# A change to a kernel

A Trainium2 kernel in raw Bass. Each change is traced through the code before it is run; then its result is given, and at the end why.

## The inputs

The reference program's inputs, by name, type and shape:

~~~text
L0_attn_x: float32 [2, 1024, 512]
L0_attn_Wq: float32 [512, 512]
L0_attn_bq: float32 [512]
L0_attn_Wk: float32 [128, 512]
L0_attn_bk: float32 [128]
L0_attn_Wv: float32 [128, 512]
L0_attn_bv: float32 [128]
L0_attn_Wo: float32 [512, 512]
L0_attn_bo: float32 [512]
L0_ffn_gate_w: float32 [1408, 512]
L0_ffn_up_w: float32 [1408, 512]
L0_ffn_down_w: float32 [512, 1408]
L0_ffn_gate_s: float32 [1408]
L0_ffn_up_s: float32 [1408]
L0_ffn_down_s: float32 [512]
~~~

## The kernel

This version passes the check below. Parts that the changes do not touch are left out, as marked.

~~~python
import itertools
from contextlib import ExitStack
import numpy as np
import concourse.bass as bass
import concourse.mybir as mybir
F32 = mybir.dt.float32
F32R = mybir.dt.float32r
BF16 = mybir.dt.bfloat16
ALU = mybir.AluOpType
ACT = mybir.ActivationFunctionType
AX = mybir.AxisListType
B, T, D = 2, 1024, 512
NKV, HD, F = 8, 16, 1408
KT = D // 128
FI = F // 128
NG = B * NKV
LEAD = 4
NP_ = 8
QPART = (0, 1, 0)
KPART = (0, 0, 1)
KEPT = 6
NC_ = 16 * len(KPART)
class Count:
    def __init__(self, sem):
        self.sem, self.v, self.after = sem, 0, {}
    def next(self, key=None, n=1):
        self.v += n
        self.after[key] = self.v
        return self.sem, n
    def at(self, key=None):
        return self.sem, self.after.get(key, 1)
# ... lines 32 to 34 left out
    def wait_ge(self, sem, value):
        if value > self.passed.get(sem, 0):
            self.passed[sem] = value
            self.e.wait_ge(sem, value)
class Blank:
    def __getattr__(self, name):
        return lambda *a, **k: self
    def __enter__(self):
        return self
    def __exit__(self, *a):
        return False
# ... lines 46 to 52 stand in the diff
    tscr = nc.dram_tensor("tscr", [3, 512, 512], F32, kind="Internal").ap()
    rscr = nc.dram_tensor("rscr", [8, 8, 1024], F32, kind="Internal").ap()
    with ExitStack() as ctx:
        def sb(name, shape, dt=F32):
            return ctx.enter_context(nc.sbuf_tensor(name, shape, dt))
        base_wo = 32 * ((nc.sbuf_base + 31) // 32)
        wo = sb("wo", [128, KT, 512])
# ... lines 60 to 62 left out
        ds = sb("ds", [128, 512])
        bv = sb("bv", [128, 128])
        bqk = sb("bqk", [128, 5])
        gs = sb("gs", [128, FI])
        us = sb("us", [128, FI])
# ... lines 68 to 81 left out
        A = sb("A", [128, 17152])
        wqk = A[:, 0:2560].rearrange("p (m k c) -> p m k c", m=5, k=KT)
        wv = A[:, 2560:3072].rearrange("p (k c) -> p k c", k=KT)
        xT = A[:, 3072:7168].rearrange("p (h k t) -> p h k t", h=2, k=KT)
        cosT = A[:, 7168:8192]
        sinT = A[:, 8192:9216]
# ... lines 88 to 96 stand in the diff
        Bn = sb("Bn", [128, NB_])
        def at(name, off, shape, dt=F32):
            return nc.alloc_sbuf_tensor_at(name, shape, dt, offset=base + off)
        sel = at("sel", base_a - base + 4 * 14720, [128, 6, 128], F32R)
# ... lines 101 to 118 left out
        Qt, Kt = [], []
# ... lines 120 to 125 left out
        Vflat = Bn[:, o:o + 2208]
# ... lines 127 to 136 left out
        PSA = ctx.enter_context(nc.psum_tensor("PSA", [128, 4, 512], F32))
        PS2 = ctx.enter_context(nc.psum_tensor("PS2", [128, 3, 512], F32))
        PV = ctx.enter_context(nc.psum_tensor("PV", [128, 512], F32))
# ... lines 140 to 163 left out
        def bank(i):
            return PS2[:, i, :] if i < 3 else PV[:, :]
        def cols_of(i, h):
            return [t[:, 512 * h:512 * h + 512] for t in (qraw[i], qrots[i], cosT, sinT)]
# ... lines 168 to 170 left out
        def count(name):
            counts.append(Count(ctx.enter_context(nc.semaphore(name))))
            return counts[-1]
        def counts_of(name, keys):
# ... lines 175 to 181 stand in the diff
        swapped_in = counts_of("swapped_in", range(2))
        rows_in = counts_of("rows_in", range(3))
        max_in = counts_of("max_in", range(3))
        max_out = counts_of("max_out", range(2))
        num_out = counts_of("num_out", range(2))
        num_in = counts_of("num_in", range(2))
        den_in, rec_out, rec_in = count("den_in"), count("rec_out"), count("rec_in")
        x1_out = counts_of("x1_out", range(1, 4))
# ... lines 190 to 196 stand in the diff
        act_ev, act_hi, act_pick = count("act_ev"), count("act_hi"), count("act_pick")
        act_split, act_exp, act_pv = count("act_split"), count("act_exp"), count("act_pv")
# ... lines 199 to 205 stand in the diff
        pool_ms = count("pool_ms")
        pool_one, pool_cs, pool_rope = count("pool_one"), count("pool_cs"), count("pool_rope")
        pool_split, pool_xb, pool_at = count("pool_split"), count("pool_xb"), count("pool_at")
        pool_low, pool_ve, pool_add = count("pool_low"), count("pool_ve"), count("pool_add")
# ... lines 210 to 212 left out
        stream = [(n, qt, g) for n in range(NG) for qh in range(2) for qt in range(4 * qh, 4 * qh + 4)
# ... lines 214 to 227 left out
        x_at = {(part // 2, 8 * (part % 2)): (0, part) for part in range(4)}
        x_at.update({(2 + part // 2, 5 + 8 * (part % 2)): (1, part) for part in range(4)})
        ffn_at, low_at = {}, {}
        for i in range(FI):
            ffn_at.setdefault(divmod(11 * 16 + 5 + 8 * (i // 2) + 3 * (i % 2), 16), []).append(i)
            low_at.setdefault(divmod(11 * 16 + 4 + 8 * (1, 1, 2, 3, 3, 4, 4, 5, 5, 6, 7)[i], 16), []).append(i)
# ... lines 234 to 248 stand in the diff
        for c in range(4 * SPLIT):
            for p in range(len(pieces(c))):
                score_bank[c, p] = len(score_bank) % 3
        oldest = len(score_bank)
        last_ring = [oldest % 3, (oldest + 1) % 3, (oldest + 2) % 3, 4, 5]
        for i, (u, g) in enumerate(itertools.product(range(SPLIT, U), crosswise)):
# ... lines 255 to 282 left out
        def gate_bank(x, q, j):
            if x and q == 2:
                return PS2[:, score_bank[4 * U - 3 + j, 0], :]
            return PSA[:, 2 * ffn_slots(x)[q] + j, :]
        def fill_series():
            return {u: 2 for u in range(U - 8, U)}
        def steps_done(u):
# ... lines 290 to 297 stand in the diff
            def product(ps, b, m, h, k, first, last, done=None):
                if b == 0 and m in (0, 4):
                    w.wait_ge(*landed[f"wq{m}"].at())
                    w.wait_ge(*landed[f"xT{h}{k}"].at())
                    pairs = [(wqk[:, m, k, :], xT[:, h, k, :])]
                elif b == 0:
                    w.wait_ge(*pool_split.at(("x0", h, k)))
                    w.wait_ge(*pool_split.at(("w0", m)))
                    pairs = [(v[m][:, k, :], t[4 * h + k][:, :]) for v, t in ((wh0, xh0), (wl0, xh0), (wh0, xl0))]
                else:
                    w.wait_ge(*pool_split.at(("x", h)))
                    w.wait_ge(*pool_split.at(("w", m)))
                    hi, lo = xh[4 * h + k][:, :], xl[:, h, k, :]
                    pairs = [(wh[m][:, k, :], hi), (wl[m][:, k, :], hi), (wh[m][:, k, :], lo)]
                for i, (v, t) in enumerate(pairs):
                    end = i == len(pairs) - 1
                    op = e.matmul(ps, v, t, start=first and i == 0, stop=last and end)
                    if end and done:
                        op.then_inc(*done)
            def fill(i, h, *ks):
# ... lines 318 to 327 stand in the diff
                c = slice(512 * h, 512 * h + 512)
                e.matmul(ps, sel[:, m0, :], hi_r[i][:, c], start=True, stop=False)
                e.matmul(ps, sel[:, m0 + 1, :], lo_r[i][:, c], start=False, stop=True).then_inc(
                    *pe_pick.next((i, h, m0)))
            def project_half(j, h, i, ks):
                b, m = jobs[j]
                clear(bank_free[i])
                for k in ks:
                    done = pe_proj.next((b, m, h)) if k == KT - 1 else None
                    product(bank(i), b, m, h, k, k == 0, k == KT - 1, done)
                if ks[-1] == KT - 1:
                    bank_free[i] = act_ev.at((b, m, h))
            def value_rows(b, t, i):
                h = t // 4
                w.wait_ge(*landed["wv"].at())
                if b == 0:
                    for k in range(KT):
                        w.wait_ge(*landed[f"xT{h}{k}"].at())
                else:
                    w.wait_ge(*landed[f"xTb{h}"].at())
                clear(bank_free[i])
                c = slice(128 * (t % 4), 128 * (t % 4) + 128)
                for k in range(KT):
                    op = e.matmul(bank(i)[:, c], xT[:, h, k, c], wv[:, k, :], start=(k == 0), stop=(k == KT - 1))
                if t % 4 == 3:
                    op.then_inc(*pe_val.next((b, h)))
                    bank_free[i] = dve_val.at((b, h))
            def maxima_half(j):
# ... lines 356 to 358 left out
                n, qt, g = stream[k]
                s = slot_of(k)
                clear(first_half_free[s] if h == 0 and first_half_free[s] else slot_free[s])
                if h == 0:
                    if n == 0:
                        for point in first_rows[qt // 4]:
                            w.wait_ge(*point)
# ... lines 366 to 372 stand in the diff
                if h == 1:
                    op.then_inc(*pe_max.next(k))
                    slot_free[s] = dve_max[s].at(k)
                    first_half_free[s] = dve_max[s].at((k, 0)) if by_halves(k) else None
            def scores(u, g, p=0):
                n, v = divmod(u, 16)
                qh, kt = divmod(v, 8)
# ... lines 380 to 383 left out
                if n == 0:
                    for point in first_rows[qh]:
                        w.wait_ge(*point)
# ... lines 387 to 389 left out
                e.matmul(score_tile(i)[:, cols], Kt[n % 3][rows, 128 * kt:128 * kt + 128],
                         Qt[n % 3][rows, g % 2, 512 * qh + cols.start:512 * qh + cols.stop], start=True, stop=True).then_inc(
# ... lines 392 to 410 left out
            def out_project(x, b, t2, banks, frees):
                for j in range(2):
                    t = 2 * t2 + j
                    ps = banks[j]
                    clear(frees[j])
                    c = slice(128 * t, 128 * t + 128)
                    for k in range(KT):
                        if b == 0:
                            w.wait_ge(*pool_split.at(("at", k)))
                            w.wait_ge(*pool_split.at(("wo", k)))
# ... lines 421 to 427 left out
                        else:
                            w.wait_ge(*landed["wo2"].at())
# ... lines 430 to 435 left out
            def flag_sum():
# ... lines 437 to 440 left out
                e.matmul(slot_pair(s)[0:1, 0, 0:1], lowb[:, :], ones[:, :], start=True, stop=True).then_inc(*pe_flag.next())
                slot_free[s], first_half_free[s] = dve_flag.at("flag"), None
            def turn_rows(x, tb, pair):
                s = ffn_slots(x)["turn", 2 * tb + pair]
                ps = slot_pair(s)
# ... lines 446 to 448 left out
                w.wait_ge(*landed["id"].at())
# ... lines 450 to 503 left out
            def feed_forward(x):
# ... lines 505 to 541 left out
                        down(x, q - 1)
                rows = range(stays(x), 4 * FI)
                order = [(t, q) for t in range(2) for q in rows[:-1]] + [(t, 4 * FI - 1) for t in range(2)]
                for t, q in order + [(t, q) for t in (2, 3) for q in rows]:
# ... lines 546 to 600 stand in the diff
                    for h, i in enumerate(pair):
                        project_half(project_at[at_u], h, i, (0, 1, 2, 3))
                if at_u == values_at:
                    for t in range(8):
                        value_rows(1, t, pair[t // 4])
# ... lines 606 to 631 left out
            w.passed, bank_free[:], slot_free[:] = start
            with e.Else():
                feed_forward(False)
        def scalar(e):
# ... lines 636 to 647 stand in the diff
            def place(dst, src, point, key):
                w.wait_ge(*point)
                e.copy(dst, src).then_inc(*act_pick.next(key))
            def round_w(m):
                w.wait_ge(*landed[f"wq{m}"].at())
                e.copy(wh0[m][:, :, :], wqk[:, m]).then_inc(*act_split.next(("w0", m)))
            def round_x(*js):
                for j in js:
                    h, k = divmod(j, KT)
                    w.wait_ge(*landed[f"xT{h}{k}"].at())
                    e.copy(xh0[j][:, :], xT[:, h, k, :]).then_inc(*act_split.next(("x0", h, k)))
            def evacuate_raw(j, h, i):
                b, m = jobs[j]
                w.wait_ge(*pe_proj.at((b, m, h)))
                w.wait_ge(*landed["bqk"].at())
                if j < 2:
                    w.wait_ge(*parts_out[j].at((0, (4, 0)[j])))
                    w.wait_ge(*pe_pick.at(((0, 1, 0), (1, 1, 4))[j]))
                else:
                    w.wait_ge(*parts_out[j % 2].at(jobs[j - 2]))
                e.activation(qraw[j % 2][:, 512 * h:512 * h + 512], bank(i), ACT.Identity, bias=bqk[:, m:m + 1]).then_inc(
                    *act_ev.next((b, m, h)))
            def round_half(j, h):
                c = slice(512 * h, 512 * h + 512)
                w.wait_ge(*pool_rope.at((j, "rope")))
                e.copy(qrots[j % 2][:, c].bitcast(F32R), qraw[j % 2][:, c]).then_inc(*act_hi.next((j, h)))
# ... lines 674 to 681 left out
            def finish(u):
                if u % 8 == 7:
# ... lines 684 to 687 left out
                    e.copy(pvs[h % 2], PV[:, :]).then_inc(*act_pv.next(h))
            def turn_rows(x, tb, pair):
# ... lines 690 to 695 left out
                for j in range(2):
                    c0 = 256 * pair + 128 * j
                    e.copy(x1Tf[tb % 2][:, :, c0:c0 + 128],
                           PSA[:, 2 * s + j, :].rearrange("p (k c) -> p k c", k=KT)).then_inc(
# ... lines 700 to 704 left out
            def gate(x, q):
                i = q % FI
                w.wait_ge(*pe_gate.at((x, q)))
                w.wait_ge(*landed["gs"].at())
# ... lines 709 to 711 left out
                e.activation(sg[q % 2], gate_bank(x, q, 0), ACT.Silu, scale=gs[:, i:i + 1]).then_inc(
                    *act_silu.next((x, q)))
            def round_h(q):
# ... lines 715 to 723 left out
                e.copy(h_parts(q)[0][:, :], sg[q % 2]).then_inc(*act_h.next(q))
            def round_x1(tb, *ks):
                for k in ks:
                    w.wait_ge(*x1_in[tb].at())
                    hi, lo = x1Tx[tb % 2]
                    e.copy(hi[:, k, :], lo[:, k, :].bitcast(F32)).then_inc(*act_x.next(("x", tb, k)))
            def round_rows(k):
# ... lines 731 to 734 left out
                e.copy(ath1[k][:, :], AT[(4 + k) % 6]).then_inc(*act_parts.next(("rows", k)))
            def round_out(k):
                w.wait_ge(*landed["wo3"].at())
# ... lines 738 to 740 left out
                e.copy(woh1[k][:, :], wo[:, k, :]).then_inc(*act_parts.next(("out", k)))
            def feed_forward(x):
# ... lines 743 to 761 left out
                for q in range(2, 4 * FI):
# ... lines 763 to 765 left out
                    if q in (8, 9, 19, 20, 30, 31):
                        first = 2 * (q in (9, 20, 31))
                        round_x1(1 + (q >= 19) + (q >= 30), first, first + 1)
# ... lines 769 to 771 left out
                        round_rows(2)
                        round_rows(3)
                    if 12 <= q < 12 + KT:
# ... lines 775 to 807 stand in the diff
                    exponent(u, g)
                    if g == 2 and at_u in project_at:
                        for h, i in enumerate(free_banks(u)):
                            evacuate_raw(project_at[at_u], h, i)
# ... lines 812 to 823 left out
            w.passed = passed
            with e.Else():
                feed_forward(False)
# ... lines 827 to 840 stand in the diff
                e.tensor_tensor(lo_r[i][:, c], cols_of(i, h)[0], hi_r[i][:, c].bitcast(F32), ALU.subtract).then_inc(
                    *dve_lo.next((i, h)))
            def place(dst, src, point, key):
                w.wait_ge(*point)
                e.tensor_copy(dst, src).then_inc(*dve_pick.next(key))
            def add_values(b, h, i):
                w.wait_ge(*pe_val.at((b, h)))
                w.wait_ge(*landed["bv"].at())
                w.wait_ge(*pool_one.at())
                e.tensor_tensor(
                    Vp[:, b, 4 * h:4 * h + 4, :, 0:HD], bank(i).rearrange("p (t v c) -> p t v c", t=4, v=NKV),
                    bv[:, :].rearrange("p (o v c) -> p o v c", o=1, v=NKV).to_broadcast([128, 4, NKV, HD]),
                    ALU.add).then_inc(*dve_val.next((b, h)))
            def maximum(k, halves=(0, 1)):
# ... lines 855 to 857 left out
                g, qt = stream[k][2], stream[k][1]
# ... lines 859 to 861 left out
                if by_halves(k):
                    for h in halves:
                        w.wait_ge(*pe_max.at((k, 0) if h == 0 else k))
                        col = nmx[:, hh % 2, c0 + 16 * (h == 0):c0 + 16 * (h == 0) + 1]
                        e.tensor_reduce(col, slot_pair(s)[:, h, :], AX.X, ALU.max, negate=True).then_inc(
                            *dve_max[s].next((k, 0) if h == 0 else k))
                else:
                    w.wait_ge(*pe_max.at(k))
# ... lines 870 to 876 stand in the diff
                if k % 16 == 0 and k > 16 and apart(hh - 1):
# ... lines 878 to 889 stand in the diff
                w.wait_ge(*dve_ms.at(("high", hh)))
                e.tensor_tensor(msp[:, 16:32], top, msp[:, 0:16].bitcast(F32), ALU.subtract).then_inc(
                    *dve_ms.next(("low", hh)))
            def turn_max(hh):
# ... lines 894 to 896 left out
                e.transpose(mrow[:, hh % 2, :], msp[:, :].bitcast(F32)).then_inc(*dve_ms.next(("turn", hh)))
# ... lines 898 to 902 left out
            def measure_rows(src, points, key):
                for point in points + before_ln:
                    w.wait_ge(*point)
# ... lines 906 to 910 left out
            def scale_rows(rows, key, done, done_key):
                w.wait_ge(*pool_ve.at(("pow", key)))
                for j, row in enumerate(rows):
                    e.tensor_scalar(row, row, mv[:, j, 0:1], ve[:, 1, j:j + 1], ALU.subtract, ALU.mult).then_inc(
# ... lines 915 to 922 left out
            def add_rows(x, b, t2, banks):
                for j, row in enumerate(rows_of(b, t2)):
                    w.wait_ge(*pe_out.at((x, b, 2 * t2 + j)))
                    w.wait_ge(*pool_xb.at((b, 7)))
                    e.tensor_tensor(row, row, banks[j], ALU.add).then_inc(*dve_y.next((x, b, 2 * t2 + j)))
            def turn_rows(tb, pair):
                s = ffn_slots(True)["turn", 2 * tb + pair]
                w.wait_ge(*pe_score.at(64 * (NG - 1) - 1))
                for j in range(2):
# ... lines 932 to 935 left out
                    e.tensor_copy(hi, src).then_inc(*dve_x.next(("copy", tb, pair, j)))
                    w.wait_ge(*dve_x.at(("copy", tb, pair, j)))
                    e.tensor_tensor(lo, src, hi.bitcast(F32), ALU.subtract).then_inc(*dve_x.next(("turn", tb, pair)))
            def turn_blocks(b, t2, y, *points):
                w.wait_ge(*dve_x1.at((b == 1, b, t2)))
                for point in points:
                    w.wait_ge(*point)
# ... lines 943 to 945 left out
            def gate(x, q):
                i = q % FI
                w.wait_ge(*act_silu.at((x, q)))
                w.wait_ge(*landed["us"].at())
# ... lines 950 to 955 left out
                e.scalar_tensor_tensor(out=out, in0=gate_bank(x, q, 1), scalar=us[:, i:i + 1], in1=sg[q % 2],
                                       op0=ALU.mult, op1=ALU.mult).then_inc(*dve_gate.next((x, q)))
# ... lines 958 to 962 left out
            def low_h(q):
# ... lines 964 to 973 left out
                e.tensor_tensor(lo[:, :], sg[q % 2], hi[:, :].bitcast(F32), ALU.subtract).then_inc(*dve_h.next((True, q)))
# ... lines 975 to 989 left out
            def scale_down(x, tb):
# ... lines 991 to 996 left out
                for t in range(4):
                    if tb >= 1:
                        w.wait_ge(*out_out[t // 2].at((x, tb - 1)))
                    e.tensor_tensor(zz(x, t), bank(t), ds[:, :], ALU.mult).then_inc(*dve_z.next((x, "scale", tb, t)))
            def add_x1(x, tb):
                for t in range(4):
                    w.wait_ge(*dve_z.at((x, "scale", tb, t)))
                    e.tensor_tensor(zz(x, t), zz(x, t), x1[tb // 2][:, 4 * (tb % 2) + t, :], ALU.add).then_inc(
                        *dve_z.next((x, "add", tb)))
                measure_rows([zz(x, t) for t in range(4)], [dve_z.at((x, "add", tb))], (x, "z", tb))
            def last_scale(x, t):
                w.wait_ge(*pe_down.at((x, "last", t)))
                w.wait_ge(*out_out[t // 2].at((x, 2)))
                e.tensor_tensor(zz(x, t), bank(t), ds[:, :], ALU.mult).then_inc(*dve_z.next((x, "scale", 3, t)))
                if t == 3:
                    w.wait_ge(*dve_z.at((x, "scale", 3, t)))
                    e.tensor_tensor(zz(x, t), zz(x, t), x1[1][:, 4 + t, :], ALU.add).then_inc(*dve_z.next((x, "last", t)))
# ... lines 1014 to 1018 left out
            def last_rows(x, t):
                w.wait_ge(*pool_ve.at((x, "pow", t)))
                e.tensor_scalar(zz(x, t), zz(x, t), mv[:, t, 0:1], ve[:, 1, t:t + 1], ALU.subtract,
                                ALU.mult).then_inc(*dve_out.next((x, 3, t)))
            def feed_forward(x):
# ... lines 1024 to 1039 left out
                for q in range(2 if x else 0, 4 * FI):
# ... lines 1041 to 1049 left out
                    if x and q in (8, 9, 19, 20, 30, 31):
                        first = 2 * (q in (9, 20, 31))
# ... lines 1052 to 1073 left out
                w.wait_ge(*landed["ds"].at())
                for point in before_ln:
                    w.wait_ge(*point)
# ... lines 1077 to 1085 left out
                for t in range(1, 4):
                    last_rows(x, t)
            for i in range(3):
                for p in (32, 96):
# ... lines 1090 to 1101 stand in the diff
            steps = itertools.count()
# ... lines 1103 to 1110 stand in the diff
                k = next(steps)
                if at_u in norm_at or at_u in out_at or at_u == values_at:
                    maximum(k, (0,))
                    if at_u in norm_at:
# ... lines 1115 to 1138 left out
            for c, v in zip(counts, v0):
                c.v = v
            w.passed, before_ln[:] = passed, ln0
            with e.Else():
# ... lines 1143 to 1153 stand in the diff
                    *pool_split.next(("w0", m)))
            def low_x(*js):
                for j in js:
                    h, k = divmod(j, KT)
                    w.wait_ge(*act_split.at(("x0", h, k)))
                    e.tensor_tensor(xl0[j][:, :], xT[:, h, k, :], xh0[j][:, :].bitcast(F32), ALU.subtract).then_inc(
# ... lines 1160 to 1166 stand in the diff
                e.tensor_tensor(msp[:, 16:32], top, msp[:, 0:16].bitcast(F32), ALU.subtract).then_inc(
                    *pool_ms.next(("low", hh)))
            def rope(j):
                b, m = jobs[j]
                raw, qrot = qraw[j % 2], qrots[j % 2]
                w.wait_ge(*act_ev.at((b, m, 1)))
                w.wait_ge(*swapped_in[j % 2].at(j))
                for h in range(2):
                    w.wait_ge(*landed[f"cos{h}"].at())
                    w.wait_ge(*landed[f"sin{h}"].at())
                e.tensor_tensor(raw, raw, cosT, ALU.mult).then_inc(*pool_rope.next((j, "cos")))
                e.tensor_tensor(qrot, qrot, sinT, ALU.mult).then_inc(*pool_rope.next((j, "sin")))
                w.wait_ge(*pool_rope.at((j, "sin")))
                e.tensor_tensor(raw, raw, qrot, ALU.add).then_inc(*pool_rope.next((j, "rope")))
            def low_half(j, h):
                raw, qrot = (t[j % 2][:, 512 * h:512 * h + 512] for t in (qraw, qrots))
                w.wait_ge(*act_hi.at((j, h)))
                e.tensor_tensor(raw, raw, qrot, ALU.subtract).then_inc(*pool_rope.next((j, h)))
            def split(src, hi, lo, key):
                e.tensor_copy(hi, src).then_inc(*pool_split.next(("hi", key)))
                w.wait_ge(*pool_split.at(("hi", key)))
                e.tensor_tensor(lo, src, hi.bitcast(F32), ALU.subtract).then_inc(*pool_split.next(key))
            def split_x(h, u):
                w.wait_ge(*landed[f"xTb{h}"].at())
# ... lines 1191 to 1194 left out
            def split_w(m, u):
                w.wait_ge(*landed[f"wq{m}"].at())
                w.wait_ge(*(pe_first.at(((0 if m == 4 else 1), 1)) if m in (0, 4) else pe_proj.at((0, m, 1))))
# ... lines 1198 to 1206 left out
            def split_wo(k, u):
                w.wait_ge(*landed["wo"].at())
# ... lines 1209 to 1211 left out
            def add_bo(b, u):
                w.wait_ge(*landed["bo"].at())
                w.wait_ge(*pe_pv.at(u - 1))
                for t in range(8):
                    w.wait_ge(*landed[f"x{b}{t // 2}"].at())
                    e.tensor_tensor(x1[b][:, t, :], x1[b][:, t, :], bo, ALU.add).then_inc(*pool_xb.next((b, t)))
            def divide(kc):
                w.wait_ge(*rec_in.at(kc))
                w.wait_ge(*num_in[kc % 2].at(kc))
                e.tensor_tensor(AT[kc % 6], AT[kc % 6], RB, ALU.mult).then_inc(*pool_at.next(kc))
            def add_low(i, u):
                low = wf[:, i].rearrange("p j c -> p (j c)").bitcast(mybir.dt.uint16).rearrange(
                    "p (j c two) -> p j c two", j=3, two=2)
                w.wait_ge(*landed[f"wf{i}"].at())
# ... lines 1226 to 1228 left out
                for j in range(3):
# ... lines 1230 to 1233 left out
                    e.tensor_copy(lowf, low[:, j, :, 0]).then_inc(*pool_low.next(("part", i, j)))
                    w.wait_ge(*pool_low.at(("part", i, j)))
                    e.tensor_tensor(lowsum, lowsum, lowf, ALU.add).then_inc(*pool_low.next((i, j)))
            def spread_of(n, key):
                w.wait_ge(*dve_st.at(("aggr", key)))
                w.wait_ge(*dve_const.at())
                e.tensor_scalar(ve[:, 0, 0:n], mv[:, 0:n, 1], 1e-5, None, ALU.add).then_inc(*pool_ve.next(("eps", key)))
                w.wait_ge(*pool_ve.at(("eps", key)))
                e.tensor_tensor(ve[:, 1, 0:n], ve[:, 0, 0:n], half[:, 0:n], ALU.pow).then_inc(*pool_ve.next(("pow", key)))
            def last_add(x, t):
                w.wait_ge(*dve_z.at((x, "scale", 3, t)))
                e.tensor_tensor(zz(x, t), zz(x, t), x1[1][:, 4 + t, :], ALU.add).then_inc(*pool_add.next((x, "last", t)))
            def last_spread(x, t):
                w.wait_ge(*dve_st.at((x, "aggr", t)))
                e.tensor_scalar(ve[:, 0, t:t + 1], mv[:, t, 1:2], 1e-5, None, ALU.add).then_inc(
# ... lines 1249 to 1252 left out
            def feed_forward(x):
# ... lines 1254 to 1264 left out
                last_add(x, 1)
                last_spread(x, 0)
                last_add(x, 2)
                last_spread(x, 1)
# ... lines 1269 to 1292 stand in the diff
            rope(0)
            for u in range(SPLIT):
                at_u = divmod(u, 16)
                if at_u in norm_at:
# ... lines 1297 to 1303 left out
                if at_u in rope_end:
                    j, what = rope_end[at_u]
                    if what == "rope":
                        w.wait_ge(*dve_ms.at(("turn", steps_done(u) // 16 - 1)))
# ... lines 1308 to 1338 left out
        def sync(e):
            w = Once(e)
            def load(dst, src, name):
                e.dma_start(dst, src).then_inc(*landed[name].next(n=16))
# ... lines 1343 to 1352 left out
            def swap_halves(j):
                b, m = jobs[j]
                w.wait_ge(*act_ev.at((b, m, 1)))
                raw, qrot = qraw[j % 2], qrots[j % 2]
                e.dma_start(qrot[0:64, :], raw[64:128, :]).then_inc(*swapped_in[j % 2].next(j, 16))
                e.dma_start(qrot[64:128, :], raw[0:64, :]).then_inc(*swapped_in[j % 2].next(j, 16))
# ... lines 1359 to 1362 left out
            def gather(n):
# ... lines 1364 to 1371 left out
                for p in (0, 64):
                    for j in range(3):
                        e.dma_start(Kt[i][p + 16 * j:p + 16 * j + 16, :].bitcast(F32), ks[KPART[j]]).then_inc(
                            *rows_in[i].next(n, 16))
                w.wait_ge(*parts_of(b, kv // 2))
                for p in (0, 64):
                    h = h0 + p // 32
                    for j in range(3):
                        e.dma_start(Qt[i][p + 16 * j:p + 16 * j + 16, :, :].bitcast(F32), qs[QPART[j], :, h:h + 2, :]).then_inc(
# ... lines 1381 to 1432 left out
            def read_blocks(tb, *points):
# ... lines 1434 to 1437 left out
                for g in range(4):
                    dst = x1Tx[tb % 2][1][32 * g:32 * g + 32, :, :].bitcast(F32).rearrange("p k (a j) -> p k a j", j=32)
# ... lines 1440 to 1520 left out
            for u in range(SPLIT):
# ... lines 1522 to 1541 left out
                if at_u in x_at:
                    b, part = x_at[at_u]
# ... lines 1544 to 1590 left out
def select_rows():
    sel = np.zeros((128, 6, 128), np.float32)
# ... lines 1593 to 1600 left out
def kernel(**inputs):
# ... lines 1602 to 1607 left out
    bqk = np.concatenate([g["L0_attn_bq"].reshape(4, 128)[:, perm], g["L0_attn_bk"][perm][None]])
# ... lines 1609 to 1611 left out
    cos, sin = np.cos(ang).astype(np.float32), np.sin(ang).astype(np.float32)
# ... lines 1613 to 1615 left out
    arrays = {
# ... lines 1617 to 1623 left out
        "bo": rows(g["L0_attn_bo"]),
        "wf": np.stack([wgu(g["L0_ffn_gate_w"]), wgu(g["L0_ffn_up_w"]),
                        g["L0_ffn_down_w"].reshape(D, FI, 128).transpose(2, 1, 0)], 2),
        "gs": g["L0_ffn_gate_s"].reshape(FI, 128).T,
        "us": g["L0_ffn_up_s"].reshape(FI, 128).T,
        "ds": rows(g["L0_ffn_down_s"]),
# ... lines 1630 to 1636 stand in the diff
    nc = bacc.Bacc("TRN2", target_bir_lowering=False, num_devices=1)
    args = [nc.dram_tensor(k, v.shape, mybir.dt.from_np(v.dtype), kind="ExternalInput").ap()
            for k, v in arrays.items()]
# ... lines 1640 to 1643 left out
~~~

## The check

Each version is built for the chip and then run in the instruction-level simulator with its race detector on. The run must end, and the outputs must be finite and agree with the reference within bounds. A version can fail by a data race, a semaphore race, a deadlock, NaN or inf, wrong values, a read of memory that it has not written, or a refusal by the build. The simulator fills memory that was never written with NaN and refuses most reads of bytes that still belong to an earlier tile.

## Change 1, to the kernel above

~~~diff
--- before.py
+++ after.py
@@ -46,7 +46,7 @@
     def __lt__(self, other):
         return True
 def post_ln_layer(nc, xT_d, x_d, wqk_d, wv_d, bqk_d, bv_d, wo_d, bo_d, wf_d, gs_d, us_d, ds_d,
-                  cos_d, sin_d, id_d, sw_d, sel_d, out_d):
+                  cos_d, sin_d, id_d, sel_d, out_d):
     mscr = nc.dram_tensor("mscr", [2, 2, 4, 512], F32, kind="Internal").ap()
     pscr = nc.dram_tensor("pscr", [2 * 5, 2, 128, 1024], F32, kind="Internal").ap()
     vscr = nc.dram_tensor("vscr", [8, 256, 1024], F32, kind="Internal").ap()
@@ -88,9 +88,7 @@
         qraw = [A[:, 9216 + 1024 * i:10240 + 1024 * i] for i in range(2)]
         qrots = [A[:, 11264 + 1024 * i:12288 + 1024 * i] for i in range(2)]
         bo = A[:, 13312:13824]
-        swap = A[:, 13824:13952]
         sel_in = A[:, 13952:14720]
-        rcos = [A[:, 15488 + 512 * i:16000 + 512 * i] for i in range(3)]
         wf = A[:, 0:16896].rearrange("p (i j c) -> p i j c", i=FI, j=3)
         NB_ = 9216 + 512 * NP_ + 2208 + 1024 + 6144 + 1024
         base = nc.sbuf_base
@@ -175,7 +173,7 @@
             return {k: count(f"{name}{k}") for k in keys}
         landed = counts_of("l_", (
             [f"xT{h}{k}" for h in range(2) for k in range(KT)] + [f"wq{m}" for m in range(5)]
-            + ["bqk", "swap", "sel", "sin0", "cos0", "sin1", "cos1", "wv", "bv", "id", "wo", "bo", "ds", "gs", "us"]
+            + ["bqk", "sel", "sin0", "cos0", "sin1", "cos1", "wv", "bv", "id", "wo", "bo", "ds", "gs", "us"]
             + [f"x{b}{part}" for b in range(B) for part in range(4)] + ["xTb0", "xTb1"]
             + [f"wf{i}" for i in range(FI)] + ["wo2", "wo3"]))
         parts_out = counts_of("parts_out", range(2))
@@ -190,7 +188,7 @@
         x1_in = counts_of("x1_in", range(1, 4))
         out_out = counts_of("out_out", range(2))
         wr_in = {(i, p): count(f"wr_in{i}_{p}") for i in range(FI) for p in range(2)}
-        pe_first, pe_swap, pe_pick = count("pe_first"), count("pe_swap"), count("pe_pick")
+        pe_first, pe_pick = count("pe_first"), count("pe_pick")
         pe_proj, pe_val, pe_max = count("pe_proj"), count("pe_val"), count("pe_max")
         pe_score, pe_pv, pe_out = count("pe_score"), count("pe_pv"), count("pe_out")
         pe_flag, pe_turn, pe_gate, pe_down = count("pe_flag"), count("pe_turn"), count("pe_gate"), count("pe_down")
@@ -199,7 +197,7 @@
         act_silu, act_h, act_x, act_parts = count("act_silu"), count("act_h"), count("act_x"), count("act_parts")
         dve_const, dve_rope, dve_lo, dve_pick = count("dve_const"), count("dve_rope"), count("dve_lo"), count("dve_pick")
         dve_val, dve_ms, dve_rec = count("dve_val"), count("dve_ms"), count("dve_rec")
-        dve_max = counts_of("dve_max", range(2))
+        dve_max = counts_of("dve_max", range(3))
         dve_y, dve_st, dve_x1, dve_flag = count("dve_y"), count("dve_st"), count("dve_x1"), count("dve_flag")
         dve_gate, dve_h, dve_x, dve_z = count("dve_gate"), count("dve_h"), count("dve_x"), count("dve_z")
         dve_out, dve_turn, dve_parts = count("dve_out"), count("dve_turn"), count("dve_parts")
@@ -234,15 +232,23 @@
         before_flag = 508
         crosswise = (0, 2, 1, 3)
         def slot_of(k):
-            return (k + (k >= before_flag)) % 2
+            return k % 3 if k <= 20 else (k + (k >= before_flag)) % 2
         def by_halves(k):
-            return stream[k][2] < 2
+            return k >= 32 and stream[k][2] < 2
+        def last_steps(hh):
+            return sorted({slot_of(k): k for k in range(16 * hh, 16 * hh + 16)}.values())
+        def joined(hh):
+            return hh >= 2
         def apart(hh):
             return 1 <= hh < 2 * NG - 1
         def low_max(hh):
             return (pool_ms if apart(hh) else dve_ms).at(("low", hh))
+        def whole(hh):
+            if joined(hh):
+                return [dve_ms.at(("join", hh))]
+            return [dve_max[slot_of(k)].at(k) for k in last_steps(hh)]
         def slot_pair(s):
-            return PSA[:, 2 * s:2 * s + 2, :]
+            return PSA[:, 2 * s:2 * s + 2, :] if s < 2 else PS2[:, 0:2, :]
         def pieces(c):
             return [slice(0, 128), slice(128, 512)] if c % 8 == 7 and c < 4 * SPLIT else [slice(0, 512)]
         score_bank = {}
@@ -290,8 +296,8 @@
             return min(2 * LEAD + 16 + 2 * (u + 1), len(stream))
         def tensor(e):
             w = Once(e)
-            bank_free, slot_free = [None] * 6, [None] * 2
-            first_half_free = [None] * 2
+            bank_free, slot_free = [None] * 6, [None] * 3
+            first_half_free = [None] * 3
             def clear(point):
                 if point:
                     w.wait_ge(*point)
@@ -318,10 +324,6 @@
                 for k in ks:
                     done = pe_first.next((i, h)) if k == KT - 1 else None
                     product(PSA[:, 2 * i + h, :], 0, (4, 0)[i], h, k, k == 0, k == KT - 1, done)
-            def swap_pairs(i, h, ps):
-                w.wait_ge(*act_ev.at(("first", i, h)))
-                w.wait_ge(*landed["swap"].at())
-                e.matmul(ps, swap, cols_of(i, h)[0], start=True, stop=True).then_inc(*pe_swap.next((i, h)))
             def pick(i, h, m0, ps, point):
                 w.wait_ge(*point)
                 w.wait_ge(*act_pick.at("sel"))
@@ -366,7 +368,7 @@
                     else:
                         w.wait_ge(*rows_in[n % 3].at(n))
                 p = 64 * (g // 2)
-                op = e.matmul(PSA[:, 2 * s + h, :], Qt[n % 3][p:p + NC_, g % 2, 128 * qt:128 * qt + 128],
+                op = e.matmul(slot_pair(s)[:, h, :], Qt[n % 3][p:p + NC_, g % 2, 128 * qt:128 * qt + 128],
                               Kt[n % 3][p:p + NC_, 512 * h:512 * h + 512], start=True, stop=True)
                 if h == 0 and by_halves(k):
                     op.then_inc(*pe_max.next((k, 0)))
@@ -546,55 +548,42 @@
                     down_tile(x, q, t, pe_down.next((x, "last", t)) if q == 4 * FI - 1 else None)
             w.wait_ge(*pool_one.at())
             e.matmul(PV[:, :], Vflat[:, 0:128], Vflat[:, 0:512], start=True, stop=True)
+            e.matmul(PV[:, 0:256], Vflat[:, 0:128], Vflat[:, 0:256], start=True, stop=True)
             fill(0, 0, 0, 1, 2, 3)
-            fill(1, 0, 0, 1)
-            swap_pairs(0, 0, bank(0))
-            fill(1, 0, 2, 3)
-            fill(0, 1, 0, 1)
-            swap_pairs(1, 0, bank(2))
-            fill(0, 1, 2, 3)
+            fill(1, 0, 0, 1, 2, 3)
+            fill(0, 1, 0, 1, 2, 3)
+            fill(1, 1, 0)
             pick(0, 0, 0, PSA[:, 0, :], dve_lo.at((0, 0)))
-            fill(1, 1, 0)
-            swap_pairs(0, 1, bank(1))
+            fill(1, 1, 1, 2, 3)
             for a in range(2):
                 pick(1, 0, 2 + 2 * a, bank(2 * a), dve_lo.at((1, 0)))
-            fill(1, 1, 1, 2, 3)
             pick(0, 1, 0, PSA[:, 1, :], dve_lo.at((0, 1)))
-            bank_free[0:3] = [act_pick.at(("q", 0, 0)), dve_rope.at((0, 1)), dve_pick.at(("q", 0, 1))]
             first_rows = [[act_pick.at(("k", 1)), dve_pick.at(("k", 1)), act_pick.at(("q", 0, 0)), dve_pick.at(("q", 0, 1))],
                           [act_pick.at(("q", 1, 0)), act_pick.at(("q", 1, 1))]]
+            for t in range(2):
+                value_rows(0, t, 3)
             w.wait_ge(*act_pick.at(("k", 1)))
             w.wait_ge(*dve_pick.at(("k", 1)))
             w.wait_ge(*act_ev.at(("first", 1, 1)))
+            bank_free[2] = dve_pick.at(("q", 0, 1))
             halves = itertools.count()
             def advance(times):
                 for _ in range(times):
                     maxima_half(next(halves))
-            advance(4)
-            swap_pairs(1, 1, bank(3))
-            value_rows(0, 0, 0)
-            for k in range(7):
+            first_jobs = itertools.product(range(2), range(2), range(KT))
+            for k in range(8 + LEAD):
                 advance(4)
+                for t in range(3 * k + 2, 3 * k + 5) if k < 2 else ():
+                    value_rows(0, t, (3, 2)[t // 4])
                 if k == 4:
                     for a, i in ((0, 2), (1, 3)):
+                        clear(bank_free[i])
                         pick(1, 1, 2 + 2 * a, bank(i), pool_cs.at("lo"))
                         bank_free[i] = act_pick.at(("q", 1, a))
-                if k < 4:
-                    value_rows(0, 2 * k + 1, (2 * k + 1) // 4)
-                    if 2 * k + 2 < 8:
-                        value_rows(0, 2 * k + 2, (2 * k + 2) // 4)
-                else:
-                    h, k0 = divmod(2 * (k - 4), 4)
-                    project_half(0, h, (2, 3)[h], (k0, k0 + 1))
-            for k in range(LEAD):
-                advance(4)
-                if k == 0:
-                    project_half(0, 1, 3, (2, 3))
-                    project_half(1, 0, 0, (0,))
-                elif k == 1:
-                    project_half(1, 0, 0, (1, 2, 3))
-                else:
-                    project_half(1, 1, 3, ((0, 1), (2, 3))[k - 2])
+                for _ in range(0 if k in (0, 1, 4, 11) else 2):
+                    j, h, part = next(first_jobs)
+                    project_half(j, h, (3, 2)[h], (part,))
+            bank_free[0] = bank_free[1] = dve_max[2].at(20)
             def background(u):
                 at_u, pair = divmod(u, 16), free_banks(u)
                 if at_u in project_at:
@@ -636,12 +625,16 @@
             w = Once(e)
             def load(dst, src, name):
                 e.dma_start(dst, src).then_inc(*landed[name].next(n=16))
-            def evacuate(i, h):
-                w.wait_ge(*pe_first.at((i, h)))
+            def evacuate_last():
+                raw, qrot, _, _ = cols_of(1, 1)
+                w.wait_ge(*pe_first.at((1, 1)))
                 w.wait_ge(*landed["bqk"].at())
-                m = (4, 0)[i]
-                e.activation(cols_of(i, h)[0], PSA[:, 2 * i + h, :], ACT.Identity, bias=bqk[:, m:m + 1]).then_inc(
-                    *act_ev.next(("first", i, h)))
+                e.activation(raw, PSA[:, 3, :], ACT.Identity, bias=bqk[:, 0:1]).then_inc(*act_ev.next(("first", 1, 1)))
+            def swap_last():
+                raw, qrot, _, _ = cols_of(1, 1)
+                w.wait_ge(*act_ev.at(("first", 1, 1)))
+                for p in (0, 64):
+                    e.copy(qrot[64 - p:128 - p, :], raw[p:p + 64, :]).then_inc(*act_ev.next("swapped"))
             def round_first(i, h, point):
                 w.wait_ge(*point)
                 e.copy(hi_r[i][:, 512 * h:512 * h + 512], cols_of(i, h)[0]).then_inc(*act_hi.next(("first", i, h)))
@@ -775,33 +768,29 @@
                         round_out(q - 12)
             load(wqk[:, 4], wqk_d[:, 4], "wq4")
             load(bqk[:, :], bqk_d, "bqk")
-            load(swap, sw_d, "swap")
             load(sel_in.rearrange("p (m c) -> p m c", m=6), sel_d, "sel")
-            evacuate(0, 0)
+            round_x(0, 1, 2, 3)
             w.wait_ge(*landed["sel"].at())
             e.copy(sel[:, :, :], sel_in.rearrange("p (m c) -> p m c", m=6)).then_inc(*act_pick.next("sel"))
+            round_x(4, 5, 6, 7)
             round_first(0, 0, dve_rope.at((0, 0)))
-            evacuate(1, 0)
-            evacuate(0, 1)
+            round_first(1, 0, dve_rope.at((1, 0)))
+            round_w(1)
             place(Kt[0][0:NC_, 0:512], PSA[0:NC_, 0, :], pe_pick.at((0, 0, 0)), ("k", 0))
-            round_first(1, 0, dve_rope.at((1, 0)))
+            place(Kt[0][64:64 + NC_, 0:512], PSA[64:64 + NC_, 0, :], pe_pick.at((0, 0, 0)), ("k", 0))
             round_first(0, 1, dve_rope.at((0, 1)))
+            evacuate_last()
             place(Qt[0][:, 0, 0:512], bank(0), pe_pick.at((1, 0, 2)), ("q", 0, 0))
-            evacuate(1, 1)
             place(Kt[0][0:NC_, 512:1024], PSA[0:NC_, 1, :], pe_pick.at((0, 1, 0)), ("k", 1))
-            round_w(1)
-            round_x(0, 1)
-            w.wait_ge(*pe_swap.at((1, 1)))
-            e.copy(cols_of(1, 1)[1], PV[:, :]).then_inc(*act_ev.next("swapped"))
+            swap_last()
+            round_w(2)
             round_first(1, 1, pool_cs.at("rope"))
-            round_x(2, 3, 4, 5, 6, 7)
-            round_w(2)
             round_w(3)
             for a, i in ((0, 2), (1, 3)):
                 place(Qt[0][:, a, 512:1024], bank(i), pe_pick.at((1, 1, 2 + 2 * a)), ("q", 1, a))
             for j in range(2):
                 for h in range(2):
-                    evacuate_raw(j, h, ((2, 3), (0, 3))[j][h])
+                    evacuate_raw(j, h, (3, 2)[h])
             for u in range(SPLIT):
                 at_u = divmod(u, 16)
                 for g in range(4):
@@ -827,14 +816,21 @@
         def vector(e):
             w = Once(e)
             before_ln = []
-            def turn_pairs(i, h, ps, rc):
-                raw, qrot, _, sin = cols_of(i, h)
-                w.wait_ge(*pe_swap.at((i, h)))
+            def turn_pairs(i, h):
+                raw, qrot, cos, sin = cols_of(i, h)
+                ps, m = PSA[:, 2 * i + h, :], (4, 0)[i]
+                w.wait_ge(*pe_first.at((i, h)))
+                w.wait_ge(*landed["bqk"].at())
                 w.wait_ge(*landed[f"sin{h}"].at())
-                e.tensor_tensor(qrot, ps, sin, ALU.mult).then_inc(*dve_rope.next(("swap", i, h)))
-                w.wait_ge(*dve_rope.at(("swap", i, h)))
-                w.wait_ge(*pool_cs.at((i, h)))
-                e.tensor_tensor(raw, rc, qrot, ALU.add).then_inc(*dve_rope.next((i, h)))
+                w.wait_ge(*landed[f"cos{h}"].at())
+                for p in (0, 64):
+                    e.scalar_tensor_tensor(out=qrot[64 - p:128 - p, :], in0=ps[p:p + 64, :], scalar=bqk[p:p + 64, m:m + 1],
+                                           in1=sin[p:p + 64, :], op0=ALU.add, op1=ALU.mult).then_inc(
+                        *dve_rope.next(("swap", i, h)))
+                e.scalar_tensor_tensor(out=raw, in0=ps, scalar=bqk[:, m:m + 1], in1=cos, op0=ALU.add, op1=ALU.mult).then_inc(
+                    *dve_rope.next(("cos", i, h)))
+                w.wait_ge(*dve_rope.at(("cos", i, h)))
+                e.tensor_tensor(raw, raw, qrot, ALU.subtract).then_inc(*dve_rope.next((i, h)))
             def low_first(i, h):
                 c = slice(512 * h, 512 * h + 512)
                 w.wait_ge(*act_hi.at(("first", i, h)))
@@ -870,7 +866,8 @@
                     e.tensor_reduce(nmx[:, hh % 2, c0:c0 + 1], slot_pair(s), AX.XY, ALU.max, negate=True).then_inc(
                         *dve_max[s].next(k))
                 if 1 in halves and k % 16 == 15:
-                    join_max(hh)
+                    if joined(hh):
+                        join_max(hh)
                     if not apart(hh):
                         split_max(hh)
                         turn_max(hh)
@@ -878,12 +875,13 @@
                     turn_max(hh - 1)
             def join_max(hh):
                 top, rest = nmx[:, hh % 2, 0:16], nmx[:, hh % 2, 16:24]
-                for k in (16 * hh + 14, 16 * hh + 15):
+                for k in last_steps(hh):
                     w.wait_ge(*dve_max[slot_of(k)].at(k))
                 e.tensor_tensor(top[:, 0:8], top[:, 0:8], rest, ALU.min).then_inc(*dve_ms.next(("join", hh)))
             def split_max(hh):
                 top = nmx[:, hh % 2, 0:16]
-                w.wait_ge(*dve_ms.at(("join", hh)))
+                for point in whole(hh):
+                    w.wait_ge(*point)
                 if hh >= 1:
                     w.wait_ge(*dve_ms.at(("turn", hh - 1)))
                 e.tensor_copy(msp[:, 0:16], top).then_inc(*dve_ms.next(("high", hh)))
@@ -1090,12 +1088,11 @@
                     e.memset(Kt[i][p:p + 18, :].bitcast(F32), 1.0).then_inc(*dve_const.next())
             e.memset(ones[:, :], 1.0).then_inc(*dve_const.next())
             e.memset(half[:, :], -0.5).then_inc(*dve_const.next())
-            turn_pairs(0, 0, bank(0), rcos[0])
+            turn_pairs(0, 0)
+            turn_pairs(1, 0)
             low_first(0, 0)
-            turn_pairs(1, 0, bank(2), rcos[2])
-            place(Kt[0][64:64 + NC_, 0:512], PSA[64:64 + NC_, 0, :], pe_pick.at((0, 0, 0)), ("k", 0))
+            turn_pairs(0, 1)
             low_first(1, 0)
-            turn_pairs(0, 1, bank(1), rcos[1])
             low_first(0, 1)
             place(Qt[0][:, 1, 0:512], bank(2), pe_pick.at((1, 0, 4)), ("q", 0, 1))
             place(Kt[0][64:64 + NC_, 512:1024], PSA[64:64 + NC_, 1, :], pe_pick.at((0, 1, 0)), ("k", 1))
@@ -1103,8 +1100,8 @@
             for k in range(8 + LEAD):
                 maximum(next(steps))
                 maximum(next(steps))
-                if k in (2, 4):
-                    add_values(0, k // 4, k // 4)
+                if k in (1, 3):
+                    add_values(0, k // 2, (3, 2)[k // 2])
             for u in range(SPLIT):
                 at_u = divmod(u, 16)
                 maximum(next(steps))
@@ -1143,11 +1140,6 @@
                 feed_forward(False)
         def gpsimd(e):
             w = Once(e)
-            def cosines(i, h, dst):
-                raw, _, cos, _ = cols_of(i, h)
-                w.wait_ge(*act_ev.at(("first", i, h)))
-                w.wait_ge(*landed[f"cos{h}"].at())
-                e.tensor_tensor(dst, raw, cos, ALU.mult).then_inc(*pool_cs.next((i, h)))
             def low_w(m):
                 w.wait_ge(*act_split.at(("w0", m)))
                 e.tensor_tensor(wl0[m][:, :, :], wqk[:, m], wh0[m][:, :, :].bitcast(F32), ALU.subtract).then_inc(
@@ -1160,7 +1152,8 @@
                         *pool_split.next(("x0", h, k)))
             def split_max(hh):
                 top = nmx[:, hh % 2, 0:16]
-                w.wait_ge(*dve_ms.at(("join", hh)))
+                for point in whole(hh):
+                    w.wait_ge(*point)
                 w.wait_ge(*dve_ms.at(("turn", hh - 1)))
                 e.tensor_copy(msp[:, 0:16], top).then_inc(*pool_ms.next(("high", hh)))
                 w.wait_ge(*pool_ms.at(("high", hh)))
@@ -1269,24 +1262,23 @@
                 last_spread(x, 2)
                 last_spread(x, 3)
             e.memset(Vflat, 1.0).then_inc(*pool_one.next())
-            cosines(0, 0, rcos[0])
-            cosines(1, 0, rcos[2])
-            cosines(0, 1, rcos[1])
+            low_x(0, 1, 2, 3)
             w.wait_ge(*dve_lo.at((0, 1)))
             low_w(1)
-            low_x(0, 1)
+            low_x(4, 5)
             raw, qrot, cos, sin = cols_of(1, 1)
-            w.wait_ge(*pe_swap.at((1, 1)))
             w.wait_ge(*act_ev.at("swapped"))
             w.wait_ge(*landed["sin1"].at())
+            w.wait_ge(*landed["cos1"].at())
             e.tensor_tensor(raw, raw, cos, ALU.mult).then_inc(*pool_cs.next("cos"))
             e.tensor_tensor(qrot, qrot, sin, ALU.mult).then_inc(*pool_cs.next("sin"))
             w.wait_ge(*pool_cs.at("sin"))
             e.tensor_tensor(raw, raw, qrot, ALU.add).then_inc(*pool_cs.next("rope"))
+            low_x(6)
             w.wait_ge(*act_hi.at(("first", 1, 1)))
             e.tensor_tensor(lo_r[1][:, 512:1024], raw, hi_r[1][:, 512:1024].bitcast(F32), ALU.subtract).then_inc(
                 *pool_cs.next("lo"))
-            low_x(2, 3, 4, 5, 6, 7)
+            low_x(7)
             low_w(2)
             low_w(3)
             w.wait_ge(*dve_ms.at(("turn", 0)))
@@ -1630,7 +1622,6 @@
         "cosT": cosT,
         "sinT": sinT,
         "ident": np.eye(128, dtype=np.float32),
-        "swap": np.roll(np.eye(128, dtype=np.float32), 64, 0),
         "sel": select_rows(),
     }
     arrays = {f"in_{k}": np.ascontiguousarray(v) for k, v in arrays.items()}
~~~

### Trace

1. The diff, hunk by hunk.
- Signature, `swap`, `rcos`, `landed["swap"]`, host array: the swap matrix and cosine scratch go.
- `pe_swap` goes; `dve_max` gets 3 counters.
- `slot_of` uses three slots up to k = 20, the third being PS2 banks 0 and 1; `by_halves` starts at k = 32; `joined`, `last_steps` and `whole` are new.
- PE: `slot_free` has 3 entries; `swap_pairs` goes; `maxima_half` writes `slot_pair(s)`.
- PE opening: fills, picks, value rows (banks 3 and 2), and first projections (banks 3 and 2) are reordered.
- ACT: `evacuate` becomes `evacuate_last` plus `swap_last`; one Kt placement is added; the order of rounding changes; raw evacuations use banks (3, 2).
- DVE: `turn_pairs` reads PSA directly; `add_values` moves to k = 1 and 3.
- Pool: `cosines` goes; both `split_max` functions wait on `whole`; `low_x` is spread out.

2. `turn_pairs` arithmetic. Is the rotation still the same? Before, row r got swap(raw)[r]·sin[r] added. Now qrot[r] = raw[r^64]·sin[r^64] is subtracted. That agrees if the two halves of `sinT` are opposite in sign; the host line for it is left out, though a half-rotation needs that sign. The operands are one PSUM tensor, one SBUF tensor and a `[P,1]` pointer at the same start partition, which is legal on DVE: the Trainium skill's PSUM page allows at most one PSUM tensor input. Both writers of qrot increment `dve_rope` before `("cos", i, h)`, which the subtraction waits for. This matches in structure.

3. PSUM reuse by the picks. `pick(0, 0, 0, PSA[:, 0, :], dve_lo.at((0, 0)))` overwrites bank 0. `low_first(0,0)` waits `act_hi`, which follows `round_first(0, 0, dve_rope.at((0, 0)))`, so the DVE reads of bank 0 are finished. `dve_lo.at((0, 1))` does the same for bank 1. Closed.

4. The last half. `evacuate_last` makes `act_ev` 1; `swap_last` increments in `for p in (0, 64)`, so `("swapped")` is 3. Pool waits for 3 before it overwrites raw, so both copies have read it. `landed["cos1"]` is now waited for there too. Closed.

5. The third slot. Step k = 2 writes PS2 banks 0 and 1. Bank 0 held the pick for `("q", 0, 0)`, copied by ACT before `("k", 1)`; PE waits `act_pick.at(("k", 1))` before any `advance`. Bank 1 has no earlier user. Slot 1 is covered by `act_ev.at(("first", 1, 1))` for bank 3, and for bank 2 by `dve_pick.at(("k", 1))`, which DVE issues after it has waited for `("cos", 1, 0)`. The last use is k = 20 (20 % 3 = 2), and `bank_free[0] = bank_free[1] = dve_max[2].at(20)` guards the successors. Closed.

6. Kt rows 64 to 111, now placed by ACT, overlap the DVE memset of rows 96 to 113. ACT waits `pe_pick.at((0, 0, 0))`, which follows `dve_lo((0, 0))`, issued on DVE after the memsets and after further DVE waits. ScalarE and VectorE queues are strict FIFO in the Trainium skill's TensorE page; no reversal shows here.

7. Value rows. Before the loop t = 0, 1; `range(3 * k + 2, 3 * k + 5)` gives 2, 3, 4 and 5, 6, 7. So t = 3 sets `bank_free[3] = dve_val.at((0, 0))` and t = 7 sets `bank_free[2] = dve_val.at((0, 1))`. DVE adds from banks 3 and 2 after four and eight maxima, which PE has issued by then. Closed.

8. Projections. `range(0 if k in (0, 1, 4, 11) else 2)` runs at k = 2, 3, 5, 6, 7, 8, 9, 10: 8·2 = 16 items, equal to 2·2·4.
- k = 2: `project_half(0, 0, 3, (0,))`, then `(1,)`. The first clears `dve_val((0, 0))`.
- k = 3: parts 2 and 3. At part 3 `ks[-1] == KT - 1`, so `bank_free[i] = act_ev.at((b, m, h))` with i = 3 and h = 0.
- k = 4: `advance(4)`, then the picks for the second query half.

9. Does the pick at k = 4 wait for something that waits for it? PE runs
`for a, i in ((0, 2), (1, 3)): clear(bank_free[i]); pick(1, 1, 2 + 2 * a, bank(i), ...)`.
For a = 0, bank 2 waits `dve_val((0, 1))`, reachable. For a = 1, `clear(bank_free[3])` waits for `act_ev` of job 0, half 0. That key is incremented only in `evacuate_raw(0, 0, 3)`.
ACT's order is: `round_w(3)`, then `place(Qt[0][:, a, 512:1024], bank(i), pe_pick.at((1, 1, 2 + 2 * a)), ("q", 1, a))` for a = 0 and 1, and only then `evacuate_raw(j, h, (3, 2)[h])`. The placement for a = 1 waits `pe_pick((1, 1, 4))`, the increment of the very pick that PE holds behind `clear`.

10. Could the wait be satisfied by an earlier count or be dropped? `act_ev` is 1 after `evacuate_last`, 3 after `swap_last`, and the first `evacuate_raw` makes it 4. PE's `w.passed` holds 1 from `act_ev.at(("first", 1, 1))`; 4 is greater, so the wait is emitted. ACT's printed list is continuous between the placements and the evacuations, so no other `act_ev` increment comes in between. PE stands at `act_ev >= 4`, and ACT stands at `pe_pick` for (1, 1, 4). Each engine takes its own waits in order, so neither passes.

11. Did the old order have this cycle? The old loop put the picks at k = 4 before the first `project_half` on banks 2 and 3 and used banks 0 and 1 for values, so no evacuation of bank 3 was pending. The new order, with two parts already run at k = 2 and two at k = 3, creates it.

12. Can PE reach k = 4 at all? `advance(4)` at k = 4 issues steps 8 and 9, which use query tiles below 4, ready through `first_rows[0]`, and slots freed by DVE. The projections need `pool_split` ("x0", 0, k) and ("w0", 1): Pool issues `low_x(0, 1, 2, 3)` and `low_w(1)` early. ACT reaches its `round_w(3)` without PE's later steps. So the stall is reached.

13. Remaining places. `whole(hh)` for hh = 0 waits the last k of each of three slots (13, 14, 15), and for hh = 1 the last k of its slots up to 31; earlier steps of a slot precede on the same counter. Nothing there fails earlier.

14. Weighing: the cycle of steps 9 and 10 depends on no timing and comes in the opening phase, before any output. No earlier race, unwritten read or illegal operand was found; the only open point is the sign of `sinT`, which would show only in finished values. The forecast is a deadlock between PE's `clear(bank_free[3])` at k = 4 and ACT's placement of `("q", 1, 1)`.

Verdict before the run: it deadlocks (chance of passing: 4 in 100).

### Result

The version deadlocked.

~~~text
DeadlockException: Deadlock detected!
simulate(): machine quiescent with 24 timeline(s) still parked — deadlock:
  core 0 I-1115: parked on SemWait { wait: SyncWait { sync_type: semaphore, id: 211, ant_name: Some("act_ev"), wait_mode: sem_ge_imm, wait_value: Some(4), wait_reg: None }, receive_overhead_ns: 29 }
  core 0 I-12146: parked on SemWait { wait: SyncWait { sync_type: semaphore, id: 203, ant_name: Some("pe_max"), wait_mode: sem_ge_imm, wait_value: Some(11), wait_reg: None }, receive_overhead_ns: 7 }
[cut]
~~~

## Trying a fix

Step 9 found it. I-1115 waits for `act_ev` at 4, PE's `clear(bank_free[3])`; I-12146 waits for `pe_max` at 11, step k = 10, which PE issues only after those picks. The message is cut after these. Bank 2 can carry both picks in turn, which leaves bank 3 to its projection.

~~~diff
--- before.py
+++ after.py
@@ -577,5 +577,5 @@
                     value_rows(0, t, (3, 2)[t // 4])
                 if k == 4:
-                    for a, i in ((0, 2), (1, 3)):
+                    for a, i in ((0, 2), (1, 2)):
                         clear(bank_free[i])
                         pick(1, 1, 2 + 2 * a, bank(i), pool_cs.at("lo"))
@@ -787,5 +787,5 @@
             round_first(1, 1, pool_cs.at("rope"))
             round_w(3)
-            for a, i in ((0, 2), (1, 3)):
+            for a, i in ((0, 2), (1, 2)):
                 place(Qt[0][:, a, 512:1024], bank(i), pe_pick.at((1, 1, 2 + 2 * a)), ("q", 1, a))
             for j in range(2):
~~~

PE's second pick now clears `("q", 1, 0)`, which ACT gives after the first pick alone. ACT then reaches `evacuate_raw`, and `project_half(0, 1, 2, ...)` at k = 5 clears `("q", 1, 1)`. No count changes, and bank 2 is not overwritten before its copy has finished. The remaining risk is a second fault behind the deadlock, in the left-out DMA order, the sign of `sinT`, or a later slot or bank handover. Chance of passing: 77 in 100.

The patched version passed the check.

The run confirms that the wait cycle is gone and that no second fault sat behind it in the check; the patched version was not run on a chip. The patch cures the fault: to free the bank for its second pick, PE now waits only for ACT's copy of the first pick. It gives up the overlap of the two picks in separate banks. Evacuating bank 3 between ACT's two placements might also serve. The `parts_out` wait in `evacuate_raw` rests on left-out lines.

## Why change 1 failed

The rule is that an engine meets the waits of its own program in order, so two engines that each hold back the other's increment never move. It comes from the code and the message. Before the change, the picks came ahead of the first `project_half`, and the values used banks 0 and 1, so neither pick waited for a raw evacuation. A chip would hang too (not run): the Trainium skill's page on debugging hangs lists unsatisfiable semaphore waits as a cause.

The trace in hindsight. The forecast was right, and the cause is the real one. Step 9 decided it, and step 10's count of `act_ev` holds.

Step 12 partly rests on left-out lines: it takes job 0 to use `("w0", 1)`, but `jobs` is not printed. The message closes its question all the same, since the vector engine's wait fits the steps issued up to the `advance(4)` of `k == 4`.

Step 2 left the sign of `sinT` open because its host line is left out. The patched version keeps `turn_pairs` with `ALU.subtract` and passed, so its values settle that doubt. The trace named no second fault, and the run showed none.

To carry over. When a change lets one result take a buffer, here a PSUM bank, before a later result goes into the same buffer, check that the draining engine's list puts the evacuation of the first ahead of its wait for the second. Compare the two engines' orders buffer by buffer, with the semaphore counts.
